# A change to a kernel

A Trainium2 kernel in Tile for eight cores. Each change is traced through the code before it is run; then its result is given, and at the end why.

## The inputs

From the reference program:

~~~python
kernel_name = 'mk_xattn_ffn_d1_seqx_r4_ef2cb3'
~~~

The reference program's inputs, by name, type and shape, before any split over the cores:

~~~text
x: bfloat16 [16, 256, 512]
fside_S2_0: bfloat16 [256]
ctx_2048: bfloat16 [16, 256, 512]
L0_xattn_k: bfloat16 [32, 512]
L0_ffn_gate_w: bfloat16 [64, 512]
L0_ffn_gate_up_proj: bfloat16 [64, 512, 384]
L0_ffn_down_proj: bfloat16 [64, 192, 512]
L0_ffn_shared_gate_w: bfloat16 [384, 512]
L0_ffn_shared_up_w: bfloat16 [384, 512]
L0_ffn_shared_down_w: bfloat16 [512, 384]
~~~

## The kernel

This version passes the check below. Lines that stand in the diff are not repeated here, as marked.

~~~python
import concourse.bass as bass
from concourse import mybir
from concourse.libnrt import PhysicalAddress, get_dma_mask_from_physical, logical_to_physical_core_id
from concourse.masks import make_identity
F16 = mybir.dt.float16
BF = mybir.dt.bfloat16
F32 = mybir.dt.float32
I32 = mybir.dt.int32
U32 = mybir.dt.uint32
ALU = mybir.AluOpType
ACT = mybir.ActivationFunctionType
AX = mybir.AxisListType
MESH = ("core_a", "core_b", "hbm")
NB, NH, NI, L, P = 16, 4, 8, 512, 128
W = 520
EPS = 1e-5
def input_shard_spec():
    return {
        "x": (None, MESH, None),
        "ctx_2048": (None, MESH, None),
        "fside_S2_0": (MESH,),
        "L0_xattn_k": (MESH, None),
        "L0_ffn_gate_up_proj": (MESH, None, None),
        "L0_ffn_down_proj": (MESH, None, None),
    }
def kernel(tc, ins, outs):
    nc = tc.nc
    out = outs[0]
    G8 = [list(range(8))]
    x_d, c_d, k_d, sk_d = ins["x"], ins["ctx_2048"], ins["L0_xattn_k"], ins["fside_S2_0"]
    gw_d = ins["L0_ffn_gate_w"]
    gu_d, dn_d = ins["L0_ffn_gate_up_proj"], ins["L0_ffn_down_proj"]
# ... lines 33 to 41 stand in the diff
        cst = es.enter_context(tc.sbuf_pool(name="cst", bufs=1))
        wk = es.enter_context(tc.sbuf_pool(name="wk", bufs=2))
        yp = es.enter_context(tc.sbuf_pool(name="yp", bufs=3))
        ps = es.enter_context(tc.psum_pool(name="ps", bufs=1))
# ... lines 46 to 54 stand in the diff
        kap = kp[:, :]
        skb = cst.tile([P, 32], BF, name="skb")
        gw = cst.tile([64, L], BF, name="gw")
        sgw = cst.tile([P, 3, L], BF, name="sgw")
        suw = cst.tile([P, 3, L], BF, name="suw")
# ... lines 60 to 145 stand in the diff
        def weight_T(blocks):
            t = pst([P, 8, P], BF, "y", 2)
            q = 0
            for src, dst, n, a in blocks:
                for f in range(n):
                    nc.tensor.transpose(t[:, q + f, :], src[:, a, f * P:(f + 1) * P], idb[:])
                q += n
            q = 0
            for src, dst, n, a in blocks:
                nc.scalar.copy(dst[:, :, a * P:(a + 1) * P], t[:, q:q + n, :])
                q += n
        xnT = cst.tile([P, 4, NH, P], F16, name="xnT")
        x2b = cst.tile([P, NH, L], BF, name="x2b")
        S = cst.tile([64, NB, NH, NI], BF, name="S")
        RT = cst.tile([P, 8, 32], BF, name="RT")
        rs_x = cst.tile([P, NH], F32, name="rs_x")
        mv_x = cst.tile([P, NH, 2], F32, name="mv_x")
        hid = cst.tile([P, 3, NH * P], F16, name="hid")
        vs, crs, ws, vcT, css, accs, xns, lgs, mxs, nms, exs, sms, rss, mvs, wts = ({} for _ in range(15))
        kvs, ys, yes, ycs = {}, {}, {}, {}
        def stats_x(h):
            st = wk.tile([P, 6], F32, name="stx")
            nc.vector.bn_stats(out=st[:], in_=x_sb[:, h, :])
            nc.vector.bn_aggr(out=mv_x[:, h, :], in_=st[:])
            nc.vector.tensor_scalar(out=rs_x[:, h:h + 1], in0=mv_x[:, h, 1:2], scalar1=EPS, scalar2=None, op0=ALU.add)
            nc.gpsimd.tensor_tensor(out=rs_x[:, h:h + 1], in0=rs_x[:, h:h + 1], in1=mhalf[:], op=ALU.pow)
        def prep(h):
            crs[h] = wk.tile([P, L], F16, name="cr")
            nc.gpsimd.tensor_copy(crs[h][:], c_sb[:, h, ::-1])
            vs[h] = wk.tile([P, L], F16, name="v")
            nc.vector.tensor_scalar(out=vs[h][:], in0=x_sb[:, h, ::-1], scalar1=mv_x[:, h, 0:1], scalar2=rs_x[:, h:h + 1], op0=ALU.subtract, op1=ALU.mult)
        def prep_w(h):
            ws[h] = wk.tile([P, L], F16, name="w_")
            nc.gpsimd.tensor_tensor(out=ws[h][:], in0=vs[h][:], in1=crs[h][:], op=ALU.mult)
        def prep_T(h):
            t = pst([P, 8, P], F16, "tp", 1)
            for m in range(4):
                nc.tensor.transpose(t[:, m, :], vs[h][:, (3 - m) * P:(4 - m) * P], idh[:])
            for m in range(4):
                nc.tensor.transpose(t[:, 4 + m, :], crs[h][:, (3 - m) * P:(4 - m) * P], idh[:])
            vcT[h] = wk.tile([P, 8, P], F16, name="vcT")
            nc.scalar.copy(vcT[h][:], t[:])
        def kv(s):
            h, g = divmod(s, 4)
            kvs[s] = yp.tile([P, 4, 2, P], F16, name="KV", bufs=4)
            for jj in range(2):
                j = g * 2 + jj
                va = vcT[h][:, 0:4, :].rearrange("p m (i b) -> p m i b", b=NB)
                ca = vcT[h][:, 4:8, j * 16:(j + 1) * 16].unsqueeze(2).to_broadcast([P, 4, NI, NB])
                nc.vector.tensor_tensor(out=kvs[s][:, :, jj, :].rearrange("p m (i b) -> p m i b", b=NB), in0=va, in1=ca, op=ALU.mult)
        def Y(s):
            h, g = divmod(s, 4)
            y = ys[s] = pst([P, 2, L], F32, "y", 2)
            for jj in range(2):
                for m in range(4):
                    nc.tensor.matmul(y[:, jj, m * P:], lhsT=kvs[s][:, m, jj, :], rhs=T[:, h, 0:L - m * P], start=(m == 0), stop=(m == 3), skip_group_check=True)
        def YE(s):
            yes[s] = yp.tile([P, 2, L], F16, name="ye")
            nc.scalar.copy(yes[s][:], ys[s][:])
        def YC(s):
            h, g = divmod(s, 4)
            ycs[s] = yp.tile([P, 2, L], F16, name="yc")
            nc.vector.tensor_tensor(out=ycs[s][:], in0=yes[s][:], in1=c_sb[:, h, :].unsqueeze(1).to_broadcast([P, 2, L]), op=ALU.mult)
        def SL(s):
            h, g = divmod(s, 4)
            if g == 0:
                accs[h] = pst([P, L], F32, "acc", 2)
                nc.tensor.matmul(accs[h][:], lhsT=idb[:], rhs=x_sb[:, h, :], start=True, stop=False)
            if g == 3:
                nc.tensor.matmul(accs[h][:], lhsT=idh[:], rhs=css[h][:], start=False, stop=False)
            for jj in range(2):
                j = g * 2 + jj
                nc.tensor.matmul(accs[h][:], lhsT=Sel[:, j * P:(j + 1) * P], rhs=ycs[s][:, jj, :], start=False, stop=(j == 7))
        def SP(h):
            sp_ = pst([P, L], F32, "sm", 1)
            nc.tensor.matmul(sp_[:], lhsT=Bo[:, h, :], rhs=ws[h][:], start=True, stop=True)
            lgs["sp"] = sp_
        def CS(h):
            css[h] = wk.tile([P, L], F16, name="cs")
            nc.vector.tensor_tensor(out=css[h][:], in0=lgs["sp"][:, ::-1], in1=c_sb[:, h, :], op=ALU.mult)
        def ln_a(h):
            st = wk.tile([P, 6], F32, name="bst")
            mvs[h] = wk.tile([P, 2], F32, name="bmv")
            rss[h] = wk.tile([P, 1], F32, name="brs")
            nc.vector.bn_stats(out=st[:], in_=accs[h][:])
            nc.vector.bn_aggr(out=mvs[h][:], in_=st[:])
            nc.vector.tensor_scalar(out=rss[h][:], in0=mvs[h][:, 1:2], scalar1=EPS, scalar2=None, op0=ALU.add)
            nc.gpsimd.tensor_tensor(out=rss[h][:], in0=rss[h][:], in1=mhalf[:], op=ALU.pow)
        n_ag = [0]
        def ln_b(h, cc):
            nb = wk.tile([P, 1], F32, name="nb")
            nc.vector.scalar_tensor_tensor(out=nb[:], in0=mvs[h][:, 0:1], scalar=-1.0, in1=rss[h][:], op0=ALU.mult, op1=ALU.mult)
            xns[h] = wk.tile([P, L], F16, name="xn")
            nc.scalar.activation(out=xns[h][:], in_=accs[h][:], func=ACT.Identity, bias=nb[:], scale=rss[h][:])
            n_ag[0] += cc.remote_dma_broadcast_einops(agd[:, h, :, :], xns[h][:], remote_sem=sem_ag, repeat="R p l -> S R p l")
            nc.scalar.copy(x2b[:, h, :], accs[h][:])
        def g_T(h):
            t3 = pst([P, 4, P], F16, "tp", 1)
            for m in range(4):
                nc.tensor.transpose(t3[:, m, :], xns[h][:, m * P:(m + 1) * P], idh[:])
            nc.scalar.copy(xnT[:, :, h, :], t3[:])
        def g_lg(h):
            lg = lgs[h] = pst([P, 64], F32, "sm", 1)
            for f in range(4):
                nc.tensor.matmul(lg[:], lhsT=xnT[:, f, h, :], rhs=gwT[:, f, :], start=(f == 0), stop=(f == 3))
            mxs[h] = wk.tile([P, 8], F32, name="mx")
            nc.vector.max(out=mxs[h][:], in_=lg[:])
            nms[h] = wk.tile([P, 1], F32, name="nm")
            nc.vector.tensor_scalar(out=nms[h][:], in0=mxs[h][:, 0:1], scalar1=-1.0, scalar2=None, op0=ALU.mult)
        def g_ex(h):
            exs[h] = wk.tile([P, 64], F32, name="ex")
            sms[h] = wk.tile([P, 1], F32, name="smx")
            nc.scalar.activation(out=exs[h][:], in_=lgs[h][:], func=ACT.Exp, bias=nms[h][:], scale=1.0, accum_out=sms[h][:])
        def g_wt(h):
            rc = wk.tile([P, 1], F32, name="rc")
            nc.vector.reciprocal(rc[:], sms[h][:])
            nc.vector.tensor_scalar(out=exs[h][:], in0=exs[h][:], scalar1=rc[:], scalar2=1e-30, op0=ALU.mult, op1=ALU.max)
            wts[h] = wk.tile([P, 64], BF, name="wt")
            nc.vector.scalar_tensor_tensor(out=wts[h][:], in0=lgs[h][:], scalar=mxs[h][:, 5:6], in1=exs[h][:], op0=ALU.is_ge, op1=ALU.mult)
        def g_S(h):
            t4 = pst([64, P], BF, "sm", 1)
            nc.tensor.transpose(t4[:], wts[h][:], idb[:])
            nc.vector.tensor_copy(S[:, :, h, :].rearrange("e b j -> e j b"), t4[:].rearrange("e (j b) -> e j b", b=NB))
        def sh_mm(dst, W, a, lo, hi):
            for f in range(4):
                nc.tensor.matmul(dst[:, lo:hi], lhsT=W[:, f, a * P:(a + 1) * P], rhs=xnT[:, f].rearrange("p h t -> p (h t)")[:, lo:hi], start=(f == 0), stop=(f == 3))
# ... lines 272 to 284 stand in the diff
                    YE(s)
                    if s >= 2:
                        SL(s - 2)
                    if g == 0:
                        if h >= 1:
                            CS(h - 1)
                        if s >= 1:
                            YC(s - 1)
                        if h >= 2:
                            g_lg(h - 2)
                        if h + 1 < NH:
                            prep(h + 1)
                        if s + 2 < 16:
                            kv(s + 2)
                        if h >= 2:
                            g_ex(h - 2)
                    elif g == 1:
                        YC(s - 1)
                        if h >= 2:
                            g_wt(h - 2)
                        if h + 1 < NH:
                            prep_T(h + 1)
                            prep_w(h + 1)
                        if s + 2 < 16:
# ... lines 309 to 320 stand in the diff
                            g_S(h - 2)
                    else:
                        YC(s - 1)
                        if s + 2 < 16:
                            kv(s + 2)
# ... lines 326 to 331 stand in the diff
                weight_T([(sgw, WT_g, 4, 0), (sgw, WT_g, 4, 1)])
                SL(14)
                g_ex(2)
                SL(15)
                ln_a(3)
                g_wt(2)
                weight_T([(suw, WT_u, 4, 0), (suw, WT_u, 4, 1)])
                g_S(2)
                ln_b(3, cc)
                gu_p = pst([P, 2, L], F32, "y", 2)
                sh_mm(gu_p[:, 0, :], WT_g, 0, 0, 384)
                g_T(3)
                sh_mm(gu_p[:, 1, :], WT_u, 0, 0, 256)
                g_lg(3)
                g_ex(3)
                g_wt(3)
                weight_T([(sgw, WT_g, 4, 2), (suw, WT_u, 4, 2)])
                g_S(3)
            n_rt = cc.remote_dma_broadcast_einops(RT[:], S[:].rearrange("e b h j -> e b (h j)"), remote_sem=sem_rt,
                                                  rearrange="R (S a) b t -> S (b R) a t")
            cc.wait_inc(sem_rt, n_rt, acquire=[RT[:]])
            cc.wait_inc(sem_ag, n_ag[0], acquire=[agd[:]])
        M = cst.tile([P, 8, 32], F16, name="M")
        C = cst.tile([P, 8, 32], F16, name="C")
        ge = cst.tile([P, 2, 8, P], F16, name="ge")
        be = cst.tile([P, 2, 8], F16, name="be")
        RHn = cst.tile([P, 8, 68], F16, name="RHn")
        Gs = cst.tile([P, 8, 4], F32, name="Gs")
        r0 = cst.tile([P, 8], F32, name="r0")
        cm = cst.tile([P, 8, 32], F32, name="cm")
        eq = cst.tile([P, 8, 32], F32, name="eq")
        u_ = cst.tile([P, 8], F32, name="u_")
        row = cst.tile([P, 8], F32, name="row")
        gi = cst.tile([P, 8], I32, name="gi")
        sr = cst.tile([P, 8], F32, name="sr")
        si = cst.tile([P, 8], I32, name="si")
        ww = cst.tile([P, 8], F32, name="ww")
        gx = cst.tile([P, 8, L], F16, name="gx")
        K = cst.tile([P, 8, 32], F16, name="K")
        cnt = cst.tile([P, 2, 8], F16, name="cnt")
        ci = cst.tile([P, 2, 8], F16, name="ci")
        RB = cst.tile([P, 2, 8, 2], F16, name="RB")
        Bs = cst.tile([P, 8, 2], F32, name="Bs")
        hp_ = cst.tile([P, 8], F32, name="hp_")
# ... lines 376 to 383 stand in the diff
        def sh_act(a, gu_p):
            sg = wk.tile([P, 512], F16, name="sg")
            nc.scalar.activation(out=sg[:], in_=gu_p[:, 0, :], func=ACT.Silu)
            nc.vector.tensor_tensor(out=hid[:, a, :], in0=gu_p[:, 1, :], in1=sg[:], op=ALU.mult)
# ... lines 388 to 396 stand in the diff
            sh_mm(gu1[:, 0, :], WT_g, 1, 0, 512)
            sh_mm(gu1[:, 1, :], WT_u, 1, 0, 512)
            bp = pst([P, 2, 8], F32, "sm", 1)
            nc.tensor.matmul(bp[:, 0, :], lhsT=U[:], rhs=C[:, :, 31], start=True, stop=True)
            nc.tensor.matmul(bp[:, 1, :], lhsT=Ui[:], rhs=C[:, :, 31], start=True, stop=True)
# ... lines 402 to 408 stand in the diff
                    nc.vector.tensor_tensor(out=ge[:, w, HV[q], :], in0=io_s[:].unsqueeze(1).to_broadcast([P, 4, P]), in1=be[:, w, HV[q]].unsqueeze(2).to_broadcast([P, 4, P]), op=ALU.is_ge)
                Gp.append(pst([P, 4, 68], F32, "acc", 2))
                for e in range(4):
                    nc.tensor.matmul(Gp[q][:, e, :], lhsT=ge[:, 0, q * 4 + e, :], rhs=RH[:, q * 4 + e, :], start=True, stop=False)
                    nc.tensor.matmul(Gp[q][:, e, :], lhsT=ge[:, 1, q * 4 + e, :], rhs=RHn[:, q * 4 + e, :], start=False, stop=True)
            def each(f):
                for q in range(2):
                    f(q, HV[q])
            each(lambda q, v: nc.vector.tensor_scalar(out=r0[:, v], in0=Gp[q][:, :, 32], scalar1=-1.0, scalar2=io_p[:], op0=ALU.mult, op1=ALU.add))
            each(lambda q, v: nc.vector.tensor_tensor(out=cm[:, v], in0=Gp[q][:, :, 0:32], in1=r0[:, v].unsqueeze(2).to_broadcast([P, 4, 32]), op=ALU.is_le))
            each(lambda q, v: nc.vector.tensor_copy(Gs[:, v], Gp[q][:, :, 32:36]))
            each(lambda q, v: nc.vector.tensor_reduce(out=u_[:, v], in_=cm[:, v], axis=AX.X, op=ALU.add))
            each(lambda q, v: nc.vector.scalar_tensor_tensor(out=row[:, v], in0=u_[:, v], scalar=16.0, in1=Gs[:, v, 1], op0=ALU.mult, op1=ALU.add))
            each(lambda q, v: nc.vector.tensor_tensor(out=gi[:, v], in0=row[:, v], in1=Gs[:, v, 2], op=ALU.add))
# ... lines 423 to 492 stand in the diff
            for hh in range(2):
                h = 2 * q + hh
                for a in range(3):
                    nc.tensor.matmul(o[:, hh, :], lhsT=hid[:, a, h * P:(h + 1) * P], rhs=WT_d[:, a, :], start=(a == 0), stop=False)
                nc.tensor.matmul(o[:, hh, :], lhsT=idb[:], rhs=x2b[:, h, :], start=False, stop=False)
            for hh in range(2):
                oh = wk.tile([P, 8, P], BF, name="oh")
                nc.vector.tensor_tensor(out=oh[:], in0=io_1[:, hh, :].unsqueeze(1).to_broadcast([P, 8, P]), in1=rcv[q][:, :, L].unsqueeze(2).to_broadcast([P, 8, P]), op=ALU.is_equal)
                for r in range(8):
                    nc.tensor.matmul(o[:, hh, :], lhsT=oh[:, r, :], rhs=rcv[q][:, r, 0:L], start=False, stop=(r == 7))
# ... lines 503 to 509 stand in the diff
                for q in range(2):
                    cc.remote_dma(falls[q][:, rank], fin[:, 2 * q:2 * q + 2], remote_sem=cc.sems[q], pid=pa.pnc, routing_id=pa.rid,
                                  dma_engine_mask=get_dma_mask_from_physical(arm.pa.phys, phys[0]))
                if rank == 0:
# ... lines 514 to 522 stand in the diff
~~~

## The check

Each version is built for the chip and then run in the instruction-level simulator with its race detector on. The run must end, and the outputs must be finite and agree with the reference within bounds. A version can fail by a data race, a semaphore race, a deadlock, NaN or inf, wrong values, a read of memory that it has not written, or a refusal by the build. The simulator fills memory that was never written with NaN and refuses most reads of bytes that still belong to an earlier tile. Tile gives a tile its slot at its first write; tiles of one tag take their slots in the order in which the code first writes them, while other ready work may be reordered; a deadlock over slots is found when the kernel is built.

## Change 1, to the kernel above

~~~diff
--- before.py
+++ after.py
@@ -33,9 +33,8 @@
     sg_d, su_d, sd_d = ins["L0_ffn_shared_gate_w"], ins["L0_ffn_shared_up_w"], ins["L0_ffn_shared_down_w"]
     kp = nc.dram_tensor("kpad", [NH, 640], BF)
     agd = nc.dram_tensor("agd", [8, NH, P, L], F16)
-    snd = nc.dram_tensor("snd", [2048 + 128, W], BF)
+    snd = nc.dram_tensor("snd", [2048 + 1024, W], BF)
     from contextlib import ExitStack
-    pid = nc.partition_id()
     def rev(ap):
         return ap[:, ::-1]
     with ExitStack() as es:
@@ -46,9 +45,7 @@
         def pst(shape, dt, tag, bufs):
             return ps.tile(shape, dt, name=tag, tag=tag, bufs=bufs)
         zk = cst.tile([NH, 128], BF, name="zk")
-        nc.gpsimd.memset(zk[:], 0.0)
-        nc.gpsimd.dma_start(out=kp[:, 0:128], in_=zk[:])
-        nc.scalar.dma_start(out=kp[:, 128:640], in_=k_d[:, :])
+        nc.vector.memset(zk[:], 0.0)
         x_sb = cst.tile([P, NH, L], BF, name="x_sb")
         c_sb = cst.tile([P, NH, L], BF, name="c_sb")
         T = cst.tile([P, NH, L], BF, name="T")
@@ -60,86 +57,102 @@
         sdw = cst.tile([P, 4, 384], BF, name="sdw")
         wgus = [cst.tile([P, 4, 4, 384], BF, name="wgu%d" % q, tag="big%d" % q) for q in range(2)]
         wdn = cst.tile([96, 8, 2, L], BF, name="wdn")
-        for h in range(NH):
+        zt = cst.tile([P, 4, W], BF, name="zt")
+        def load_xc(h):
             nc.sync.dma_start(out=x_sb[:, h, :], in_=x_d[:, h * NI:(h + 1) * NI, :].rearrange("b i l -> i b l"))
             nc.sync.dma_start(out=c_sb[:, h, :], in_=c_d[:, h * NI:(h + 1) * NI, :].rearrange("b i l -> i b l"))
-            if h == 0:
-                nc.scalar.dma_start(out=T[:], in_=bass.AP(kap.tensor, 1, [[1, P], [640, NH], [1, L]]))
-                nc.sync.dma_start(out=skb[:], in_=sk_d[:].unsqueeze(0).to_broadcast([P, 32]))
-        nc.sync.dma_start(out=gw[:], in_=gw_d[:, :])
-        nc.sync.dma_start(out=sgw[:], in_=sg_d[:, :].rearrange("(a p) f -> p a f", p=P))
-        nc.sync.dma_start(out=suw[:], in_=su_d[:, :].rearrange("(a p) f -> p a f", p=P))
-        nc.sync.dma_start(out=sdw[:], in_=sd_d[:, :].rearrange("(a p) f -> p a f", p=P))
-        for e in range(8):
-            nc.sync.dma_start(out=wgus[e // 4][:, e % 4], in_=gu_d[e].rearrange("(a p) f -> p a f", p=P))
-            nc.sync.dma_start(out=wdn[:, e], in_=dn_d[e].rearrange("(a p) f -> p a f", p=96))
-        zt = cst.tile([P, 4, W], BF, name="zt")
-        nc.gpsimd.memset(zt[:], 0.0)
-        for q in range(4):
-            nc.sync.dma_start(out=snd[q * 512:(q + 1) * 512, :].rearrange("(p a) f -> p a f", a=4), in_=zt[:])
+        with tc.manual_schedule(engines={mybir.EngineType.SP, mybir.EngineType.Activation}):
+            nc.scalar.dma_start(out=kp[:, 128:640], in_=k_d[:, :])
+            nc.sync.dma_start(out=x_sb[:, 0, :], in_=x_d[:, 0:NI, :].rearrange("b i l -> i b l"))
+            nc.scalar.dma_start(out=kp[:, 0:128], in_=zk[:])
+            nc.sync.dma_start(out=c_sb[:, 0, :], in_=c_d[:, 0:NI, :].rearrange("b i l -> i b l"))
+            nc.sync.dma_start(out=skb[:], in_=sk_d[:].unsqueeze(0).to_broadcast([P, 32]))
+            for h in range(NH):
+                nc.scalar.dma_start(out=T[:, h, :], in_=bass.AP(kap.tensor, 1 + 640 * h, [[1, P], [1, L]]))
+            for h in range(1, NH):
+                load_xc(h)
+            nc.sync.dma_start(out=gw[:], in_=gw_d[:, :])
+            nc.sync.dma_start(out=sgw[:], in_=sg_d[:, :].rearrange("(a p) f -> p a f", p=P))
+            nc.sync.dma_start(out=suw[:], in_=su_d[:, :].rearrange("(a p) f -> p a f", p=P))
+            nc.sync.dma_start(out=sdw[:], in_=sd_d[:, :].rearrange("(a p) f -> p a f", p=P))
+            for e in range(8):
+                nc.sync.dma_start(out=wgus[e // 4][:, e % 4], in_=gu_d[e].rearrange("(a p) f -> p a f", p=P))
+                nc.sync.dma_start(out=wdn[:, e], in_=dn_d[e].rearrange("(a p) f -> p a f", p=96))
+            for q in range(4):
+                nc.sync.dma_start(out=snd[q * 512:(q + 1) * 512, :].rearrange("(p a) f -> p a f", a=4), in_=zt[:])
         idh = cst.tile([P, P], F16, name="idh")
         idb = cst.tile([P, P], BF, name="idb")
-        make_identity(nc, idh[:])
-        make_identity(nc, idb[:])
         E = cst.tile([P, NB], F16, name="E")
-        with nc.allow_low_precision(reason="0/1 entries"):
-            nc.vector.tensor_reduce(out=E[:], in_=idh[:].rearrange("p (i b) -> p b i", b=NB), axis=AX.X, op=ALU.add)
         Sel = cst.tile([P, 8 * 144], F16, name="Sel")
-        nc.gpsimd.memset(Sel[:], 0.0)
-        nc.vector.tensor_copy(Sel[:].rearrange("p (j x) -> p j x", x=144)[:, :, 0:NB], E[:].unsqueeze(1).to_broadcast([P, NI, NB]))
         Mi = cst.tile([P, NI], F32, name="Mi")
-        nc.vector.tensor_reduce(out=Mi[:], in_=idh[:].rearrange("p (i b) -> p i b", b=NB), axis=AX.X, op=ALU.add)
         skm = cst.tile([P, NH, NI], F32, name="skm")
-        nc.vector.tensor_tensor(out=skm[:], in0=skb[:].rearrange("p (h i) -> p h i", i=NI), in1=Mi[:].unsqueeze(1).to_broadcast([P, NH, NI]), op=ALU.mult)
         skp = cst.tile([P, NH], F32, name="skp")
-        nc.vector.tensor_reduce(out=skp[:], in_=skm[:], axis=AX.X, op=ALU.add)
         Bo = cst.tile([P, NH, P], F16, name="Bo")
-        for h in range(NH):
-            nc.gpsimd.tensor_scalar(out=Bo[:, h, :].rearrange("p (j b) -> p j b", b=NB), in0=E[:].unsqueeze(1).to_broadcast([P, NI, NB]), scalar1=skp[:, h:h + 1], scalar2=None, op0=ALU.mult)
         U = cst.tile([P, P], F16, name="U")
-        nc.gpsimd.memset(U[:], 1.0)
-        nc.gpsimd.affine_select(out=U[:], in_=U[:], pattern=[[1, P]], compare_op=ALU.is_gt, fill=0.0, base=0, channel_multiplier=-1)
         Ui = cst.tile([P, P], F16, name="Ui")
-        nc.gpsimd.memset(Ui[:], 1.0)
-        nc.gpsimd.affine_select(out=Ui[:], in_=Ui[:], pattern=[[1, P]], compare_op=ALU.is_ge, fill=0.0, base=0, channel_multiplier=-1)
         io_s = cst.tile([P, P], F16, name="io_s")
-        nc.gpsimd.iota(io_s[:], pattern=[[1, P]], base=0, channel_multiplier=0, allow_small_or_imprecise_dtypes=True)
         io_t = cst.tile([P, 32], F32, name="io_t")
-        nc.gpsimd.iota(io_t[:], pattern=[[1, 32]], base=0, channel_multiplier=0, allow_small_or_imprecise_dtypes=True)
         io_p = cst.tile([P, 1], F32, name="io_p")
-        nc.gpsimd.iota(io_p[:], pattern=[[1, 1]], base=0, channel_multiplier=1, allow_small_or_imprecise_dtypes=True)
-        io_1 = cst.tile([P, 2, P], F16, name="io_1")
-        nc.gpsimd.iota(io_1[:], pattern=[[128, 2], [1, P]], base=1, channel_multiplier=0, allow_small_or_imprecise_dtypes=True)
-        dump_p = cst.tile([P, 1], F32, name="dump_p")
-        nc.gpsimd.iota(dump_p[:], pattern=[[1, 1]], base=2048, channel_multiplier=1, allow_small_or_imprecise_dtypes=True)
+        io_1 = cst.tile([P, 2, P], BF, name="io_1")
+        dump = cst.tile([P, 8], F32, name="dump")
         pi = cst.tile([P, 1], I32, name="pi")
-        nc.gpsimd.iota(pi[:], pattern=[[1, 1]], base=0, channel_multiplier=1)
         pr = cst.tile([P, 2], I32, name="pr")
-        nc.vector.tensor_scalar(out=pr[:, 0:1], in0=pi[:], scalar1=7, scalar2=9, op0=ALU.bitwise_and, op1=ALU.logical_shift_left)
-        nc.vector.tensor_scalar(out=pr[:, 1:2], in0=pi[:], scalar1=3, scalar2=None, op0=ALU.logical_shift_right)
         prf = cst.tile([P, 2], F32, name="prf")
-        nc.vector.tensor_copy(prf[:], pr[:])
         E8 = cst.tile([P, 8], F32, name="E8")
         R8 = cst.tile([P, P], F16, name="R8")
-        nc.vector.tensor_reduce(out=E8[:], in_=idh[:].rearrange("p (b r) -> p r b", r=8), axis=AX.X, op=ALU.add)
-        nc.vector.tensor_tensor(out=R8[:].rearrange("p (b r) -> p b r", r=8), in0=U[:].rearrange("p (b r) -> p b r", r=8), in1=E8[:].unsqueeze(1).to_broadcast([P, 16, 8]), op=ALU.mult)
         rs2 = cst.tile([P, 2, 8], F16, name="rs2")
-        nc.vector.memset(rs2[:], 1.0)
-        nc.vector.memset(rs2[:, :, 0:1], 0.0)
         rst = cst.tile([P, 8, 32], F16, name="rst")
-        nc.vector.memset(rst[:], 1.0)
-        nc.vector.memset(rst[:, :, 0:1], 0.0)
         RH = cst.tile([P, 8, 68], F16, name="RH")
-        for e in range(8):
-            nc.vector.tensor_copy(RH[:, e, 33:35], prf[:])
-        nc.vector.memset(RH[:, :, 35:36], 1.0)
         mhalf = cst.tile([P, 1], F32, name="mhalf")
-        nc.gpsimd.memset(mhalf[:], -0.5)
         gwT = cst.tile([P, 4, 64], BF, name="gwT")
-        tp = pst([P, 4, 64], BF, "tp", 1)
-        for f in range(4):
-            nc.tensor.transpose(tp[:, f, :], gw[:, f * P:(f + 1) * P], idb[0:64, 0:64])
-        nc.vector.tensor_copy(gwT[:], tp[:])
+        eb = cst.tile([P, 8, W], BF, name="eb")
+        def const_0():
+            nc.gpsimd.memset(mhalf[:], -0.5)
+            nc.gpsimd.memset(idh[:], 0.0)
+            nc.gpsimd.affine_select(out=idh[:], in_=idh[:], pattern=[[-1, P]], compare_op=ALU.not_equal, fill=1.0, base=0, channel_multiplier=1)
+            nc.vector.memset(Sel[:], 0.0)
+        def const_1():
+            with nc.allow_low_precision(reason="0/1 entries"):
+                nc.vector.tensor_reduce(out=E[:], in_=idh[:].rearrange("p (i b) -> p b i", b=NB), axis=AX.X, op=ALU.add)
+            nc.vector.tensor_copy(Sel[:].rearrange("p (j x) -> p j x", x=144)[:, :, 0:NB], E[:].unsqueeze(1).to_broadcast([P, NI, NB]))
+            nc.vector.tensor_copy(idb[:], idh[:])
+        def const_2():
+            nc.vector.tensor_reduce(out=Mi[:], in_=idh[:].rearrange("p (i b) -> p i b", b=NB), axis=AX.X, op=ALU.add)
+            nc.vector.tensor_tensor(out=skm[:], in0=skb[:].rearrange("p (h i) -> p h i", i=NI), in1=Mi[:].unsqueeze(1).to_broadcast([P, NH, NI]), op=ALU.mult)
+            nc.vector.tensor_reduce(out=skp[:], in_=skm[:], axis=AX.X, op=ALU.add)
+        def const_Bo(h):
+            nc.gpsimd.tensor_scalar(out=Bo[:, h, :].rearrange("p (j b) -> p j b", b=NB), in0=E[:].unsqueeze(1).to_broadcast([P, NI, NB]), scalar1=skp[:, h:h + 1], scalar2=None, op0=ALU.mult)
+        def const_3():
+            tg = pst([P, 4, 64], BF, "sm", 1)
+            for f in range(4):
+                nc.tensor.transpose(tg[:, f, :], gw[:, f * P:(f + 1) * P], idb[0:64, 0:64])
+            nc.scalar.copy(gwT[:], tg[:])
+        def const_4():
+            nc.gpsimd.memset(zt[:], 0.0)
+            nc.gpsimd.memset(eb[:, :, L:W], 0.0)
+        def const_5():
+            nc.gpsimd.memset(U[:], 1.0)
+            nc.gpsimd.affine_select(out=U[:], in_=U[:], pattern=[[1, P]], compare_op=ALU.is_gt, fill=0.0, base=0, channel_multiplier=-1)
+            nc.gpsimd.memset(Ui[:], 1.0)
+            nc.gpsimd.affine_select(out=Ui[:], in_=Ui[:], pattern=[[1, P]], compare_op=ALU.is_ge, fill=0.0, base=0, channel_multiplier=-1)
+            nc.gpsimd.iota(io_s[:], pattern=[[1, P]], base=0, channel_multiplier=0, allow_small_or_imprecise_dtypes=True)
+            nc.gpsimd.iota(io_t[:], pattern=[[1, 32]], base=0, channel_multiplier=0, allow_small_or_imprecise_dtypes=True)
+            nc.gpsimd.iota(io_p[:], pattern=[[1, 1]], base=0, channel_multiplier=1, allow_small_or_imprecise_dtypes=True)
+            nc.gpsimd.iota(io_1[:], pattern=[[128, 2], [1, P]], base=1, channel_multiplier=0, allow_small_or_imprecise_dtypes=True)
+            nc.gpsimd.iota(dump[:], pattern=[[128, 8]], base=2048, channel_multiplier=1, allow_small_or_imprecise_dtypes=True)
+            nc.gpsimd.iota(pi[:], pattern=[[1, 1]], base=0, channel_multiplier=1)
+        def const_6():
+            nc.gpsimd.memset(rs2[:], 1.0)
+            nc.gpsimd.memset(rs2[:, :, 0:1], 0.0)
+            nc.gpsimd.memset(rst[:], 1.0)
+            nc.gpsimd.memset(rst[:, :, 0:1], 0.0)
+            nc.gpsimd.memset(RH[:, :, 35:36], 1.0)
+            nc.vector.tensor_scalar(out=pr[:, 0:1], in0=pi[:], scalar1=7, scalar2=9, op0=ALU.bitwise_and, op1=ALU.logical_shift_left)
+            nc.vector.tensor_scalar(out=pr[:, 1:2], in0=pi[:], scalar1=3, scalar2=None, op0=ALU.logical_shift_right)
+            nc.vector.tensor_reduce(out=E8[:], in_=idh[:].rearrange("p (b r) -> p r b", r=8), axis=AX.X, op=ALU.add)
+            nc.vector.tensor_tensor(out=R8[:].rearrange("p (b r) -> p b r", r=8), in0=U[:].rearrange("p (b r) -> p b r", r=8), in1=E8[:].unsqueeze(1).to_broadcast([P, 16, 8]), op=ALU.mult)
+            nc.vector.tensor_copy(prf[:], pr[:])
+            nc.vector.tensor_copy(RH[:, :, 33:35], prf[:].unsqueeze(1).to_broadcast([P, 8, 2]))
         WT_g = cst.tile([P, 4, 384], BF, name="WT_g")
         WT_u = cst.tile([P, 4, 384], BF, name="WT_u")
         WT_d = cst.tile([P, 3, L], BF, name="WT_d")
@@ -272,13 +285,17 @@
         with tc.collective(replica_groups=G8, shared_outs=[agd[:], RT[:]], sems=2) as cc:
             sem_ag, sem_rt = cc.sems
             with tc.manual_schedule(engines={mybir.EngineType.PE, mybir.EngineType.DVE, mybir.EngineType.Activation, mybir.EngineType.Pool}):
+                const_0()
                 stats_x(0)
                 prep(0)
+                const_1()
                 prep_T(0)
                 kv(0)
+                const_2()
                 stats_x(1)
                 kv(1)
                 prep_w(0)
+                const_Bo(0)
                 for s in range(16):
                     h, g = divmod(s, 4)
                     Y(s)
@@ -309,12 +326,18 @@
                             kv(s + 2)
                         if h < 2:
                             stats_x(h + 2)
+                        if h == 0:
+                            const_Bo(1)
+                            const_Bo(2)
                     elif g == 2:
                         if h >= 1:
                             ln_a(h - 1)
                         YC(s - 1)
                         if s + 2 < 16:
                             kv(s + 2)
+                        if h == 0:
+                            const_3()
+                            const_Bo(3)
                         if h >= 1:
                             ln_b(h - 1, cc)
                         if h >= 2:
@@ -326,6 +349,12 @@
                         if h >= 1:
                             g_T(h - 1)
                         SP(h)
+                        if h == 0:
+                            const_4()
+                        elif h == 1:
+                            const_5()
+                        elif h == 2:
+                            const_6()
                 CS(3)
                 YC(15)
                 g_lg(2)
@@ -376,8 +405,6 @@
         cv = cst.tile([P, 8], F32, name="cv")
         pos = cst.tile([P, 8], F32, name="pos")
         okv = cst.tile([P, 8], F32, name="okv")
-        eb = cst.tile([P, 8, W], BF, name="eb")
-        nc.gpsimd.memset(eb[:, :, L:W], 0.0)
         giu, siu = gi[:].bitcast(U32), si[:].bitcast(U32)
         agf = agd[:].rearrange("r h p l -> (r h p) l")
         HV = (slice(0, 4), slice(4, 8))
@@ -388,9 +415,9 @@
         with tc.manual_schedule(engines={mybir.EngineType.PE, mybir.EngineType.DVE, mybir.EngineType.Activation, mybir.EngineType.Pool}):
             sh_mm(gu_p[:, 0, :], WT_g, 0, 384, 512)
             sh_mm(gu_p[:, 1, :], WT_u, 0, 256, 512)
-            sh_act(0, gu_p)
             nc.vector.tensor_scalar(out=M[:], in0=RT[:], scalar1=0.0, scalar2=None, op0=ALU.is_gt)
             nc.vector.tensor_tensor_scan(out=C[:].rearrange("p e t -> p (e t)"), data0=rst[:].rearrange("p e t -> p (e t)"), data1=M[:].rearrange("p e t -> p (e t)"), initial=0.0, op0=ALU.mult, op1=ALU.add)
+            sh_act(0, gu_p)
             nc.scalar.copy(RH[:, :, 36:68], RT[:])
             nc.scalar.copy(RH[:, :, 0:32], C[:])
             gu1 = pst([P, 2, L], F32, "y", 2)
@@ -402,7 +429,6 @@
             nc.vector.tensor_scalar(out=be[:], in0=bp[:], scalar1=255.0, scalar2=None, op0=ALU.min)
             nc.vector.tensor_copy(RH[:, :, 32], be[:, 0, :])
             nc.scalar.mul(RHn[:], RH[:], -1.0)
-            sh_act(1, gu1)
             Gp = []
             for q in range(2):
                 for w in range(2):
@@ -423,70 +449,92 @@
             for e in range(8):
                 nc.gpsimd.indirect_dma_start(out=gx[:, e, :], out_offset=None, in_=agf,
                                              in_offset=bass.IndirectOffsetOnAxis(ap=giu[:, e:e + 1], axis=0))
-            each(lambda q, v: nc.vector.tensor_tensor(out=eq[:, v], in0=io_t[:].unsqueeze(1).to_broadcast([P, 4, 32]), in1=u_[:, v].unsqueeze(2).to_broadcast([P, 4, 32]), op=ALU.is_equal))
-            each(lambda q, v: nc.vector.tensor_tensor(out=eq[:, v], in0=Gp[q][:, :, 36:68], in1=eq[:, v], op=ALU.mult))
-            each(lambda q, v: nc.vector.tensor_reduce(out=ww[:, v], in_=eq[:, v], axis=AX.X, op=ALU.add))
-            nc.vector.tensor_tensor(out=K[:], in0=C[:], in1=be[:, 0, :].unsqueeze(2).to_broadcast([P, 8, 32]), op=ALU.add)
-            nc.vector.scalar_tensor_tensor(out=K[:], in0=K[:], scalar=128.0, in1=M[:], op0=ALU.is_le, op1=ALU.mult)
-            with nc.allow_low_precision(reason="counts up to 16"):
-                nc.vector.tensor_reduce(out=cnt[:].rearrange("p q e -> p e q"), in_=K[:].rearrange("p e (q t) -> p e q t", q=2), axis=AX.X, op=ALU.add)
-            nc.vector.tensor_tensor_scan(out=ci[:].rearrange("p q e -> p (q e)"), data0=rs2[:].rearrange("p q e -> p (q e)"), data1=cnt[:].rearrange("p q e -> p (q e)"), initial=0.0, op0=ALU.mult, op1=ALU.add)
-            rp = pst([P, 2], F32, "sm", 1)
-            nc.tensor.matmul(rp[:], lhsT=R8[:], rhs=ci[:, :, 7], start=True, stop=True)
-            nc.vector.tensor_tensor(out=ci[:], in0=ci[:], in1=cnt[:], op=ALU.subtract)
-            nc.vector.tensor_tensor(out=RB[:, 0], in0=ci[:].rearrange("p q e -> p e q"), in1=rp[:].unsqueeze(1).to_broadcast([P, 8, 2]), op=ALU.add)
-            nc.vector.tensor_tensor(out=RB[:, 0, :, 1], in0=RB[:, 0, :, 1], in1=C[:, :, 15], op=ALU.subtract)
-            nc.vector.tensor_scalar(out=RB[:, 1], in0=RB[:, 0], scalar1=-1.0, scalar2=None, op0=ALU.mult)
-            Bp = pst([P, 8, 2], F32, "sm", 1)
-            for e in range(8):
-                for w in range(2):
-                    nc.tensor.matmul(Bp[:, e, :], lhsT=ge[:, w, e, :], rhs=RB[:, w, e, :], start=(w == 0), stop=(w == 1))
-            nc.vector.tensor_scalar(out=hp_[:], in0=u_[:], scalar1=16.0, scalar2=None, op0=ALU.is_ge)
-            nc.vector.tensor_tensor(out=row[:], in0=row[:], in1=Gs[:, :, 2], op=ALU.add)
-            nc.vector.tensor_copy(Bs[:], Bp[:])
-            nc.vector.scalar_tensor_tensor(out=cv[:], in0=u_[:], scalar=16.0, in1=Gs[:, :, 2], op0=ALU.mult, op1=ALU.add)
-            nc.vector.tensor_tensor(out=pos[:], in0=Bs[:, :, 1], in1=Bs[:, :, 0], op=ALU.subtract)
-            nc.vector.scalar_tensor_tensor(out=cv[:], in0=hp_[:], scalar=-256.0, in1=cv[:], op0=ALU.mult, op1=ALU.add)
-            nc.vector.tensor_tensor(out=pos[:], in0=pos[:], in1=hp_[:], op=ALU.mult)
-            nc.vector.tensor_scalar(out=eb[:, :, L], in0=cv[:], scalar1=1.0, scalar2=None, op0=ALU.add)
-            nc.vector.tensor_tensor(out=pos[:], in0=pos[:], in1=Bs[:, :, 0], op=ALU.add)
-            nc.vector.tensor_tensor(out=pos[:], in0=pos[:], in1=r0[:], op=ALU.add)
-            nc.vector.scalar_tensor_tensor(out=okv[:], in0=pos[:], scalar=127.5, in1=Gs[:, :, 3], op0=ALU.is_le, op1=ALU.mult)
-            nc.vector.scalar_tensor_tensor(out=sr[:], in0=Gs[:, :, 1], scalar=0.25, in1=pos[:], op0=ALU.mult, op1=ALU.add)
-            nc.vector.scalar_tensor_tensor(out=sr[:], in0=hp_[:], scalar=1024.0, in1=sr[:], op0=ALU.mult, op1=ALU.add)
-            nc.vector.scalar_tensor_tensor(out=sr[:], in0=sr[:], scalar=dump_p[:], in1=okv[:], op0=ALU.subtract, op1=ALU.mult)
-            nc.vector.tensor_scalar(out=si[:], in0=sr[:], scalar1=dump_p[:], scalar2=None, op0=ALU.add)
             weight_T([(sdw, WT_d, 3, 0), (sdw, WT_d, 3, 1)])
+            sh_act(1, gu1)
             weight_T([(sdw, WT_d, 3, 2), (sdw, WT_d, 3, 3)])
             gu2 = pst([P, 2, L], F32, "y", 2)
             sh_mm(gu2[:, 0, :], WT_g, 2, 0, 512)
             sh_mm(gu2[:, 1, :], WT_u, 2, 0, 512)
+            each(lambda q, v: nc.vector.tensor_tensor(out=eq[:, v], in0=io_t[:].unsqueeze(1).to_broadcast([P, 4, 32]), in1=u_[:, v].unsqueeze(2).to_broadcast([P, 4, 32]), op=ALU.is_equal))
+            each(lambda q, v: nc.vector.tensor_tensor(out=eq[:, v], in0=Gp[q][:, :, 36:68], in1=eq[:, v], op=ALU.mult))
+            each(lambda q, v: nc.vector.tensor_reduce(out=ww[:, v], in_=eq[:, v], axis=AX.X, op=ALU.add))
+            def bucket():
+                nc.vector.tensor_tensor(out=K[:], in0=C[:], in1=be[:, 0, :].unsqueeze(2).to_broadcast([P, 8, 32]), op=ALU.add)
+                nc.vector.scalar_tensor_tensor(out=K[:], in0=K[:], scalar=128.0, in1=M[:], op0=ALU.is_le, op1=ALU.mult)
+                with nc.allow_low_precision(reason="counts up to 16"):
+                    nc.vector.tensor_reduce(out=cnt[:].rearrange("p q e -> p e q"), in_=K[:].rearrange("p e (q t) -> p e q t", q=2), axis=AX.X, op=ALU.add)
+                nc.vector.tensor_tensor_scan(out=ci[:].rearrange("p q e -> p (q e)"), data0=rs2[:].rearrange("p q e -> p (q e)"), data1=cnt[:].rearrange("p q e -> p (q e)"), initial=0.0, op0=ALU.mult, op1=ALU.add)
+                rp = pst([P, 2], F32, "sm", 1)
+                nc.tensor.matmul(rp[:], lhsT=R8[:], rhs=ci[:, :, 7], start=True, stop=True)
+                nc.vector.tensor_tensor(out=ci[:], in0=ci[:], in1=cnt[:], op=ALU.subtract)
+                nc.vector.tensor_tensor(out=RB[:, 0], in0=ci[:].rearrange("p q e -> p e q"), in1=rp[:].unsqueeze(1).to_broadcast([P, 8, 2]), op=ALU.add)
+                nc.vector.tensor_tensor(out=RB[:, 0, :, 1], in0=RB[:, 0, :, 1], in1=C[:, :, 15], op=ALU.subtract)
+                nc.vector.tensor_scalar(out=RB[:, 1], in0=RB[:, 0], scalar1=-1.0, scalar2=None, op0=ALU.mult)
+                Bp = pst([P, 8, 2], F32, "sm", 1)
+                for e in range(8):
+                    for w in range(2):
+                        nc.tensor.matmul(Bp[:, e, :], lhsT=ge[:, w, e, :], rhs=RB[:, w, e, :], start=(w == 0), stop=(w == 1))
+                nc.vector.tensor_scalar(out=hp_[:], in0=u_[:], scalar1=16.0, scalar2=None, op0=ALU.is_ge)
+                nc.vector.tensor_tensor(out=row[:], in0=row[:], in1=Gs[:, :, 2], op=ALU.add)
+                nc.vector.tensor_copy(Bs[:], Bp[:])
+                nc.vector.scalar_tensor_tensor(out=cv[:], in0=u_[:], scalar=16.0, in1=Gs[:, :, 2], op0=ALU.mult, op1=ALU.add)
+                nc.vector.tensor_tensor(out=pos[:], in0=Bs[:, :, 1], in1=Bs[:, :, 0], op=ALU.subtract)
+                nc.vector.scalar_tensor_tensor(out=cv[:], in0=hp_[:], scalar=-256.0, in1=cv[:], op0=ALU.mult, op1=ALU.add)
+                nc.vector.tensor_tensor(out=pos[:], in0=pos[:], in1=hp_[:], op=ALU.mult)
+                nc.vector.tensor_scalar(out=eb[:, :, L], in0=cv[:], scalar1=1.0, scalar2=None, op0=ALU.add)
+                nc.vector.tensor_tensor(out=pos[:], in0=pos[:], in1=Bs[:, :, 0], op=ALU.add)
+                nc.vector.tensor_tensor(out=pos[:], in0=pos[:], in1=r0[:], op=ALU.add)
+                nc.vector.scalar_tensor_tensor(out=okv[:], in0=pos[:], scalar=127.5, in1=Gs[:, :, 3], op0=ALU.is_le, op1=ALU.mult)
+                nc.vector.scalar_tensor_tensor(out=sr[:], in0=Gs[:, :, 1], scalar=0.25, in1=pos[:], op0=ALU.mult, op1=ALU.add)
+                nc.vector.scalar_tensor_tensor(out=sr[:], in0=hp_[:], scalar=1024.0, in1=sr[:], op0=ALU.mult, op1=ALU.add)
+                nc.vector.tensor_tensor(out=sr[:], in0=sr[:], in1=dump[:], op=ALU.subtract)
+                nc.vector.tensor_tensor(out=sr[:], in0=sr[:], in1=okv[:], op=ALU.mult)
+                nc.vector.tensor_tensor(out=si[:], in0=sr[:], in1=dump[:], op=ALU.add)
+            gxTs, gys, hds, scat = {}, {}, {}, []
+            def x_T(e):
+                t = pst([P, 4, P], F16, "acc", 2)
+                for f in range(4):
+                    nc.tensor.transpose(t[:, f, :], gx[:, e, f * P:(f + 1) * P], idh[:])
+                gxTs[e] = wk.tile([P, 4, P], F16, name="gxT")
+                nc.vector.tensor_copy(gxTs[e][:], t[:])
+            def x_gu(e):
+                gy = gys[e] = pst([P, 2, L], F32, "y", 2)
+                gu = gy[0:96, 0, :].rearrange("p (a t) -> p a t", a=4)
+                for a in range(4):
+                    for f in range(4):
+                        nc.tensor.matmul(gu[:, a, :], lhsT=wgus[e // 4][:, e % 4, f, a * 96:(a + 1) * 96], rhs=gxTs[e][:, f, :], start=(f == 0), stop=(f == 3))
+                sl = wk.tile([96, 2, P], F16, name="sl")
+                nc.scalar.activation(out=sl[:], in_=gu[:, 0:2, :], func=ACT.Silu)
+                hds[e] = wk.tile([96, 2, P], F16, name="hd")
+                nc.vector.tensor_tensor(out=hds[e][:], in0=gu[:, 2:4, :], in1=sl[:], op=ALU.mult)
+            def x_dn(e):
+                eo = gys[e][:, 1, :]
+                for a in range(2):
+                    nc.tensor.matmul(eo, lhsT=hds[e][:, a, :], rhs=wdn[:, e, a, :], start=(a == 0), stop=(a == 1))
+                nc.scalar.activation(out=eb[:, e, 0:L], in_=eo, func=ACT.Copy, scale=ww[:, e:e + 1])
+                d = nc.gpsimd.indirect_dma_start(out=snd[:, :], out_offset=bass.IndirectOffsetOnAxis(ap=siu[:, e:e + 1], axis=0),
+                                                 in_=eb[:, e, :], in_offset=None)
+                for p in scat:
+                    tc.declare_no_dep(d.ins, p.ins, reason="the rows of two experts' slots differ")
+                scat.append(d)
+            x_T(0)
             sh_act(2, gu2)
-        for e in range(8):
-            t = pst([P, 4, P], F16, "tp", 1)
-            for f in range(4):
-                nc.tensor.transpose(t[:, f, :], gx[:, e, f * P:(f + 1) * P], idh[:])
-            gxT = wk.tile([P, 4, P], F16, name="gxT")
-            nc.vector.tensor_copy(gxT[:], t[:])
-            gu = pst([96, 4, P], F32, "y", 2)
-            for a in range(4):
-                for f in range(4):
-                    nc.tensor.matmul(gu[:, a, :], lhsT=wgus[e // 4][:, e % 4, f, a * 96:(a + 1) * 96], rhs=gxT[:, f, :], start=(f == 0), stop=(f == 3))
-            sl = wk.tile([96, 2, P], F16, name="sl")
-            nc.scalar.activation(out=sl[:], in_=gu[:, 0:2, :], func=ACT.Silu)
-            hd = wk.tile([96, 2, P], F16, name="hd")
-            nc.vector.tensor_tensor(out=hd[:], in0=gu[:, 2:4, :], in1=sl[:], op=ALU.mult)
-            eo = pst([P, L], F32, "y", 2)
-            for a in range(2):
-                nc.tensor.matmul(eo[:], lhsT=hd[:, a, :], rhs=wdn[:, e, a, :], start=(a == 0), stop=(a == 1))
-            nc.scalar.activation(out=eb[:, e, 0:L], in_=eo[:], func=ACT.Copy, scale=ww[:, e:e + 1])
-            nc.gpsimd.indirect_dma_start(out=snd[:, :], out_offset=bass.IndirectOffsetOnAxis(ap=siu[:, e:e + 1], axis=0),
-                                         in_=eb[:, e, :], in_offset=None)
+            for e in range(8):
+                if e + 1 < 8:
+                    x_T(e + 1)
+                x_gu(e)
+                if e == 0:
+                    bucket()
+                if e >= 1:
+                    x_dn(e - 1)
+            x_dn(7)
         rcv = [cst.tile([P, 8, W], BF, name="rcv%d" % q) for q in range(2)]
         fin = cst.tile([P, NH, L], BF, name="fin")
         with tc.collective(replica_groups=G8, shared_outs=[r[:] for r in rcv], sems=2) as cc:
             for q in range(2):
                 n1 = cc.remote_dma_broadcast_einops(rcv[q][:], snd[q * 1024:(q + 1) * 1024, :], remote_sem=cc.sems[q], rearrange="R (S k) n -> S k R n")
+                for p in scat:
+                    tc.add_manual_dep(cc.last_trigger.ins, p.ins.name, mybir.DependencyInfo(mybir.DependencyClass.Sync, mybir.DependencyReason.DATA), reason="every expert's rows")
                 cc.wait_inc(cc.sems[q], n1, acquire=[rcv[q][:]])
         for q in range(2):
             o = pst([P, 2, L], F32, "y", 2)
@@ -503,7 +551,7 @@
                 nc.scalar.copy(fin[:, 2 * q + hh, :], o[:, hh, :])
         falls = [cst.tile([P, 8, 2, L], BF, name="fall%d" % q, tag="big%d" % q) for q in range(2)]
         with tc.collective(replica_groups=G8, shared_outs=[f[:] for f in falls], sems=2) as cc:
-            for arm in tc.SwitchCoreId([mybir.EngineType.Pool], n=512):
+            for arm in tc.SwitchCoreId([mybir.EngineType.Pool, mybir.EngineType.SP], n=512):
                 rank = arm.logical % 8
                 phys = [logical_to_physical_core_id(arm.logical - rank + r, arm.node_id_4, trn_type="TRN2") for r in range(8)]
                 pa = PhysicalAddress.from_phys(phys[0], node_id=arm.node_id_4)
@@ -514,9 +562,6 @@
                     total = sum(bin(get_dma_mask_from_physical(p, phys[0])).count("1") for p in phys)
                     for q in range(2):
                         cc.wait_inc(cc.sems[q], total, acquire=[falls[q][:]])
-        with tc.If(pid == 0):
-            for q in range(2):
-                for j in range(NI):
-                    eng = nc.sync if j % 2 else nc.scalar
-                    ov = out[:, :, :].rearrange("b (r q h j) l -> q j b r h l", j=NI, h=2, q=2)
-                    eng.dma_start(out=ov[q, j], in_=falls[q][j * 16:(j + 1) * 16])
+                        ov = out[:, :, :].rearrange("b (r q h j) l -> q j b r h l", j=NI, h=2, q=2)
+                        for j in range(NI):
+                            nc.sync.dma_start(out=ov[q, j], in_=falls[q][j * 16:(j + 1) * 16])
~~~

### Trace

1. The diff in order.
 - `snd` grows to 3072 rows and `pid` goes.
 - The `zk` memset moves to the Vector engine, and the `kp` DMAs move into a manually ordered SP/Activation block.
 - That block also holds the x, ctx, `T` (now per h), weight and `snd` zeroing loads. The `zt` memset leaves this place.
 - The constants become functions `const_0` to `const_6` and `const_Bo`, called inside the main schedule. `io_1` becomes bf16 and `dump` becomes [P, 8].
 - `gwT` is built through tag "sm" instead of "tp".
 - `sh_act(0)` and `sh_act(1)` move, and the index arithmetic becomes `bucket()`.
 - The expert loop becomes a pipeline `x_T`/`x_gu`/`x_dn` on tags "acc" and "y", with `declare_no_dep` between scatters.
 - Manual edges are added to the collective triggers.
 - The output DMAs move into the rank-0 arm on SP.

2. `kp` path. `nc.vector.memset(zk[:], 0.0)` is written before `nc.scalar.dma_start(out=kp[:, 0:128], in_=zk[:])`, so that read has a writer. The `T` loads read `kap` from 1 + 640h, with furthest element 1 + 127 + 511 = 639 inside row h, the last of its 640. They come after both `kp` writes. Closed by the order of the lines.

3. `zt` path. The printed lines naming `zt` are its creation `zt = cst.tile([P, 4, W], BF, name="zt")`, the four DMAs `nc.sync.dma_start(out=snd[q * 512:(q + 1) * 512, :]..., in_=zt[:])`, and `nc.gpsimd.memset(zt[:], 0.0)` inside `const_4`. The old text had the memset directly before the DMAs, and the diff removes it there. `const_4` is called at `SP(h)` with h == 0, that is s = 3 of the main loop, in a block opened after the collective begins. Does anything write `zt` before the DMAs are traced?

4. Tracing by order of execution of the Python: the SP block runs first. q = 0 emits a DMA reading `zt` into rows 0..511, and q = 3 does the same into rows 1536..2047. At that moment `zt` has had no write. Dependencies come from the access history, so the read gets no read-after-write edge. The later memset becomes a write after a read and is ordered behind the DMAs, the reverse of what is wanted. The function definition standing below the block does not help, since its call comes later still. The DMAs are the last on SP's list, behind the weight loads, but that late position in time is no order. The memset itself waits for them. The bytes read are never-written SBUF.

5. Do those bytes matter? Rows of `snd` not hit by a scatter keep them. The two broadcasts together read rows 0..2047, and `rcv` feeds `is_equal` and the matmul rhs. Zero times NaN would spread, so the values would not be hidden even if the read were let through. The fault at the read itself comes first.

6. Other late constants. `mhalf` is set in `const_0` before `stats_x(0)` uses it. `idh` is set there before `prep_T(0)`. `idb` and `Sel` are set in `const_1` before `SL(0)`. `skp` is set in `const_2` before `const_Bo(0)`. `Bo` for h = 1, 2 is written at s = 1 and for h = 3 at s = 2, before `SP(3)`. `U`, `pi` and `io_*` come at s = 7, and `R8` reads `U` at s = 11. `gwT` is written at s = 2, before `g_lg(0)` at s = 8. Each of these is written ahead of its read; `zt` alone is inverted.

7. Operand legality of the moves. The Pool memsets, iota and affine_select touch SBUF only, and the `tg` evacuation is `nc.scalar.copy` from PSUM, which the Trainium skill's PSUM page allows. `io_1` holds 1..256, all exact in bf16. `eb[:, :, L]` already holds the matching values in bf16.

8. Tag "y" (2 slots of 2 banks). `gu_p` is in A and `gu1` in B. The first `weight_T` needs A, and `sh_act(0, gu_p)` stands earlier. The second needs B, and `sh_act(1, gu1)` stands between the two. `gu2` takes A after the first copies. `x_gu(0)` takes B after the second copies, and `x_gu(1)` takes A after `sh_act(2, gu2)`. A middle trip, e = 4: `x_gu(4)` needs the slot of e = 2, whose last reader `x_dn(2)` was written in trip 3. Last trip, `x_gu(7)` needs e = 5, freed by `x_dn(5)` in trip 6. No cycle. Within a slot, `gu` is in bank 0 and `eo` in bank 1.

9. Tag "acc": `Gp[0]` and `Gp[1]` hold both slots. Their last printed reads are the `eq` products, before `x_T(0)`. Tag "sm": `bp`, then `rp` and `Bp` in `bucket()`, each read before the next is written. PSUM sums to 4 + 2 + 1 + 1 = 8 banks. Closed.

10. Scatters with `declare_no_dep`. `dump` is 128e + p + 2048, maximum 7·128 + 127 + 2048 = 3071, within 3072 rows. Invalid slots of two experts never share a dump row, and the reason line states that valid rows differ. The triggers get explicit edges from all eight scatters.

11. Output DMAs. `falls[q]` is acquired by `cc.wait_inc(cc.sems[q], total, acquire=[falls[q][:]])`, and the SP DMAs are in the same arm, which now includes SP in the switch. How the acquire reaches SP is builder behaviour and does not decide anything here.

12. Forecast: the `zt` read in step 4 precedes every write on every schedule, since the only ordering edge points the other way. It should surface as a read of never-written bytes. A build complaint about a tile with no slot at its read, or a build deadlock over it, is a second possibility. NaN in the output is a third, if the copy is tolerated.

Verdict before the run: it reads memory that it has not written, or goes out of bounds (chance of passing: 6 in 100).

### Result

The version read memory that it had not written, or went out of bounds.

~~~text
concourse.bass_interp.WorkerFailure: Worker process crashed during simulation: 1 (exit code 1), 2 (exit code 1), 3 (exit code 1), 4 (exit code 1), 5 (exit code 1), 6 (exit code 1), 7 (exit code 1), 8 (exit code 1)
Worker 1 raised RuntimeError: Attempt to read data for sbuf tensor zt_119 (id: 18) accessed memory that's uninitialized
(The other workers' errors are in this exception's `raised`, and on stderr.)
~~~

## Trying a fix

Steps 3 and 4 found it. The message's `zt_119` is the tile `zt`, read by four `snd` DMAs before `const_4` fills it. The repair writes the memset at the tile's creation; moving the DMAs instead would break up the ordered SP list.

~~~diff
--- before.py
+++ after.py
@@ -59,4 +59,5 @@
         wdn = cst.tile([96, 8, 2, L], BF, name="wdn")
         zt = cst.tile([P, 4, W], BF, name="zt")
+        nc.gpsimd.memset(zt[:], 0.0)
         def load_xc(h):
             nc.sync.dma_start(out=x_sb[:, h, :], in_=x_d[:, h * NI:(h + 1) * NI, :].rearrange("b i l -> i b l"))
@@ -129,5 +130,4 @@
             nc.scalar.copy(gwT[:], tg[:])
         def const_4():
-            nc.gpsimd.memset(zt[:], 0.0)
             nc.gpsimd.memset(eb[:, :, L:W], 0.0)
         def const_5():
~~~

The memset now precedes the four DMAs in the code, so each read of `zt` waits for it, and the whole tile is written. It is one Pool instruction outside any ordered block and adds no tile. The remaining risk is a second fault hidden so far, in the scatters with `declare_no_dep`, the trigger edges or the output DMAs on SP, since the first run stopped early. Chance of passing: 82 in 100.

The patched version passed the check.

The pass confirms that the missing earlier write was the fault, and no second one showed; the patched version was not run on a chip. The patch cures it and gives up only the deferral of the `zt` memset. "moving the DMAs instead would break up the ordered SP list" is false: they are its last four entries, so issuing them in `const_4` after the memset, another place to mend, leaves the rest in order.

## Why change 1 failed

Tile draws dependencies from the access history, in the order in which the code issues instructions. A read with no earlier write has nothing to wait for, and a later write is ordered behind it. Before the change, the memset stood directly ahead of the DMAs.

A chip could be harmed too: nothing in the printed code sets those SBUF bytes before the DMAs, `snd` rows that no scatter hits keep them, and the broadcasts carry them into `rcv`. A stale column `L` could match `io_1`, or a stale NaN times zero could spread in the matmul. The chip outcome is not run.

The trace in hindsight. The forecast was right. Steps 3 and 4 decided it and hold. Recounted: 1 + 127 + 511 = 639, the last of 640 elements; 7·128 + 127 + 2048 = 3071, the last of 3072 rows; PSUM 4 + 2 + 1 + 1 = 8 banks; `const_4` at s = 3, `const_5` at s = 7, `const_6` at s = 11. The result settles step 12's doubt whether the build would refuse first: it did not. Step 9's "last printed reads" are the last ones, since every marked line stands in the diff. Step 10's distinct valid rows lean on the reason string; step 11 leaves the builder's acquire open. Step 8 passes over `weight_T([(sgw, WT_g, 4, 2), (suw, WT_u, 4, 2)])`, which takes a "y" slot between `gu_p` and `gu1`, so its letters A and B are assumed; its finding of no cycle does not depend on them, since every reader that frees a slot is still written before the tile that needs it. The patched version keeps the lines of these steps and passed.

To carry over. When a change defers initialisation into functions called later, check for each buffer that its first write is still issued before its first read, DMA sources included; the function's place in the text does not count, its call does.
